# A change to a kernel

A Trainium2 kernel in Tile. Each change is traced through the code before it is run; then its result is given, and at the end why.

## The inputs

From the reference program:

~~~python
kernel_name = 'mk_sandwich_d1_jaxref_r8_e87f48'
~~~

The reference program's inputs, by name, type and shape:

~~~text
L0_attn_hidden_states: float32 [1, 2048, 256]
L0_attn_Wqkv_w: float32 [4096, 256]
L0_attn_Wqkv_b: float32 [4096]
L0_attn_lambda_q1: float32 [128]
L0_attn_lambda_k1: float32 [128]
L0_attn_lambda_q2: float32 [128]
L0_attn_lambda_k2: float32 [128]
L0_attn_subln_w: float32 [256]
L0_attn_out_w: float32 [256, 2048]
L0_attn_out_b: float32 [256]
L0_ffn_SU_ug: float32 [256]
L0_ffn_SU_dp: float32 [1024]
L0_ffn_Wscale_ug: float32 [2048]
L0_ffn_Wscale_dp: float32 [256]
L0_ffn_W_up: float32 [1024, 256]
L0_ffn_W_gate: float32 [1024, 256]
L0_ffn_W_down: float32 [256, 1024]
~~~

## The kernel

This version passes the check below.

~~~python
import math
from contextlib import ExitStack
import concourse.bass as bass
import concourse.tile as tile
from concourse import mybir
from concourse.bass import ts
from concourse.masks import make_causal_mask, make_identity
from concourse._compat import with_exitstack
F32 = mybir.dt.float32
AF = mybir.ActivationFunctionType
ALU = mybir.AluOpType
AX = mybir.AxisListType
PSUM = bass.MemoryType.PSUM
P = 128
S = 2048
HID = 256
H = 16
KV = 8
D = 128
NPAIR = H // 2
NG = KV // 2
INTER = 1024
NT = S // P
NB = S // 512
NFC = INTER // P
EPS = 1e-5
LAMBDA_INIT = 0.8 - 0.6 * math.exp(-0.3 * 1)
SCALE = D ** (-0.5)
MASKED = -1e30
LOWEST = -3e38
C_QKB = 0
C_SUBLN = 24
C_SUUG = 26
C_SUDP = 28
C_WSUG = 36
NCOL = 52
@with_exitstack
def kernel_body(
    ctx: ExitStack,
    tc: tile.TileContext,
    x: bass.AP,
    wqkvT: bass.AP,
    vbias: bass.AP,
    lams: bass.AP,
    outwT: bass.AP,
    outb: bass.AP,
    cols: bass.AP,
    wscale_dp: bass.AP,
    wupT: bass.AP,
    wgateT: bass.AP,
    wdownT: bass.AP,
    had: bass.AP,
    out: bass.AP,
):
    nc = tc.nc
    const = ctx.enter_context(tc.tile_pool(name="const", bufs=1))
    ident = const.tile([P, P], F32, name="ident")
    make_identity(nc, ident)
    mask = const.tile([P, P], F32, name="mask")
    make_causal_mask(nc, mask, MASKED)
    mhalf = const.tile([P, 4], F32, name="mhalf")
    nc.gpsimd.memset(mhalf, -0.5)
    colv = const.tile([P, NCOL], F32, name="colv")
    hadm = const.tile([P, P], F32, name="hadm")
    outb_bc = const.tile([P, HID], F32, name="outb_bc")
    nlam = const.tile([P, 1], F32, name="nlam")
    acc = const.tile([P, NT, HID], F32, name="acc")
    def rstd_of(pool, src, n, tag):
        st = pool.tile([P, 4, 6], F32, tag="st" + tag, name="st" + tag)
        mv = pool.tile([P, 4, 2], F32, tag="mv" + tag, name="mv" + tag)
        for t in range(n):
            nc.vector.bn_stats(st[:, t, :], src[:, t, :])
            nc.vector.bn_aggr(mv[:, t, :], st[:, t, :])
        ve = pool.tile([P, 4], F32, tag="ve" + tag, name="ve" + tag)
        nc.vector.tensor_scalar(ve, mv[:, :, 1], EPS, None, ALU.add)
        rstd = pool.tile([P, 4], F32, tag="rs" + tag, name="rs" + tag)
        nc.gpsimd.tensor_tensor(rstd, ve, mhalf, ALU.pow)
        return mv, rstd
    def normalise(dst, src, mv, rstd, t):
        nc.vector.tensor_scalar(
            dst, src, mv[:, t, 0:1], rstd[:, t : t + 1], ALU.subtract, ALU.mult
        )
    x4 = x.rearrange("(b t p) d -> b p t d", p=P, t=4)
    out4 = out.rearrange("(b t p) d -> b p t d", p=P, t=4)
    with ExitStack() as actx:
        wpool = actx.enter_context(tc.tile_pool(name="wpool", bufs=2))
        xtp = actx.enter_context(tc.tile_pool(name="xtp", bufs=1))
        xnT = xtp.tile([P, 2, S], F32, name="xnT")
        wsrc = wqkvT.rearrange("(c p) o -> p c o", p=P)
        def load_qkv(g, engine, pieces=1):
            wq = wpool.tile([P, 2, 1024], F32, tag="wq", name=f"wq_{g}")
            vb = wpool.tile([P, 256], F32, tag="vb", name=f"vb_{g}")
            step = 512 // pieces
            for lo in range(0, 512, step):
                engine.dma_start(
                    wq[:, :, lo : lo + step], wsrc[:, :, g * 512 + lo : g * 512 + lo + step]
                )
            for lo, at in ((512, 2048 + g * 256), (768, 3072 + g * 256)):
                engine.dma_start(wq[:, :, lo : lo + 256], wsrc[:, :, at : at + 256])
            return wq, vb
        def load_vb(g, vb):
            nc.gpsimd.dma_start(vb, vbias[:, ts(g, 256)].to_broadcast([P, 256]))
        def load_wo(g):
            wo = wpool.tile([P, 2, 2, HID], F32, tag="wo", name=f"wo_{g}")
            nc.gpsimd.dma_start(
                wo.rearrange("p h c o -> p (h c) o"),
                outwT[ts(g, 512), :].rearrange("(k p) o -> p k o", p=P),
            )
            return wo
        def scale_wo(wo):
            for c in range(2):
                nc.vector.tensor_scalar(
                    wo[:, :, c, :],
                    wo[:, :, c, :],
                    colv[:, C_SUBLN + c : C_SUBLN + c + 1],
                    1.0 - LAMBDA_INIT,
                    ALU.mult,
                    ALU.mult,
                )
        qkp = actx.enter_context(tc.tile_pool(name="qkp", bufs=1))
        ep = actx.enter_context(tc.tile_pool(name="ep", bufs=2))
        op = actx.enter_context(tc.tile_pool(name="op", bufs=2))
        sm = actx.enter_context(tc.tile_pool(name="sm", bufs=3))
        ps_s = actx.enter_context(tc.tile_pool(name="ps_s", bufs=2, space=PSUM))
        ps_t = actx.enter_context(tc.tile_pool(name="ps_t", bufs=2, space=PSUM))
        ps_o = actx.enter_context(tc.tile_pool(name="ps_o", bufs=2, space=PSUM))
        def project_heads(g, nb, wq, heads, pairs=range(3), both=True):
            cols4 = ts(nb, 512)
            for j2 in pairs:
                pp = ps_s.tile([P, 1024], F32, tag="sc", name=f"pp_{g}_{nb}_{j2}")
                for h in range(2):
                    j = 2 * j2 + h
                    for c in range(2):
                        nc.tensor.matmul(
                            pp[:, ts(h, 512)],
                            lhsT=wq[:, c, ts(j, P)],
                            rhs=xnT[:, c, cols4],
                            start=(c == 0),
                            stop=(c == 1),
                        )
                for h in range(2):
                    j = 2 * j2 + h
                    col = g * 4 + j if j < 4 else H + g * 2 + j - 4
                    bias = colv[:, C_QKB + col : C_QKB + col + 1]
                    dst = heads[j][:, cols4]
                    if h == 0 or not both:
                        nc.scalar.activation(dst, pp[:, ts(h, 512)], AF.Identity, bias=bias)
                    else:
                        nc.vector.tensor_scalar(dst, pp[:, ts(h, 512)], bias, None, ALU.add)
        def project_values(g, nb, wq, vb, vt):
            pp = ps_s.tile([P, 1024], F32, tag="sc", name=f"pv_{g}_{nb}")
            for t in range(4):
                for c in range(2):
                    nc.tensor.matmul(
                        pp[:, ts(t, 256)],
                        lhsT=xnT[:, c, ts(nb * 4 + t, P)],
                        rhs=wq[:, c, 768:1024],
                        start=(c == 0),
                        stop=(c == 1),
                    )
            nc.vector.tensor_tensor(
                vt[:, ts(nb, 4), :],
                pp.rearrange("p (t e) -> p t e", e=256),
                vb.unsqueeze(1).to_broadcast([P, 4, 256]),
                ALU.add,
            )
        def heads_of(g):
            heads = [qkp.tile([P, S], F32, tag=f"h{j}", name=f"h{j}_{g}") for j in range(6)]
            return heads, qkp.tile([P, NT, 256], F32, tag="v", name=f"v_{g}")
        with tc.tile_pool(name="xin", bufs=4, side="right") as xin, tc.tile_pool(
            name="xsm", bufs=2, side="right"
        ) as xsm, tc.manual_schedule():
            xts = []
            for b in range(NB):
                xt = xin.tile([P, 4, HID], F32, tag="xt", name=f"xt_{b}")
                nc.sync.dma_start(xt, x4[b])
                xts.append(xt)
            wq, vb = load_qkv(0, nc.scalar, pieces=2)
            nc.gpsimd.dma_start(colv, cols)
            load_vb(0, vb)
            heads, vt = heads_of(0)
            lt = xsm.tile([P, 4, D], F32, tag="lt", name="lt", bufs=1)
            def norm_in(b):
                xt = xts[b]
                mv, rstd = rstd_of(xsm, xt, 4, "x")
                for t in range(4):
                    normalise(xt[:, t, :], xt[:, t, :], mv, rstd, t)
            def turn_in(b):
                xt = xts[b]
                pst = [
                    ps_t.tile([P, 512], F32, tag="tp", name=f"pst{c}_{b}") for c in range(2)
                ]
                for t in range(4):
                    for c in range(2):
                        nc.tensor.transpose(
                            pst[c][:, ts(t, P)], xt[:, t, ts(c, P)], ident
                        )
                nc.scalar.copy(xnT[:, 0, ts(b, 512)], pst[0])
                nc.vector.tensor_copy(xnT[:, 1, ts(b, 512)], pst[1])
            norm_in(0)
            turn_in(0)
            for b in range(NB):
                project_heads(0, b, wq, heads, both=False)
                if b + 1 < NB:
                    norm_in(b + 1)
                    turn_in(b + 1)
                project_values(0, b, wq, vb, vt)
            nc.gpsimd.dma_start(
                lt.rearrange("p k d -> p (k d)"), lams.to_broadcast([P, 4 * D])
            )
            nc.gpsimd.dma_start(outb_bc, outb.to_broadcast([P, HID]))
            nc.gpsimd.dma_start(hadm, had)
            wo = load_wo(0)
            lp = xsm.tile([P, 2, D], F32, tag="lp", name="lp", bufs=1)
            ls = xsm.tile([P, 2], F32, tag="ls", name="ls", bufs=1)
            for k in range(2):
                nc.vector.tensor_mul(lp[:, k, :], lt[:, 2 * k, :], lt[:, 2 * k + 1, :])
            nc.vector.tensor_reduce(ls, lp, AX.X, ALU.add)
            le = xsm.tile([P, 2], F32, tag="le", name="le", bufs=1)
            nc.scalar.activation(le, ls, AF.Exp)
            nc.vector.scalar_tensor_tensor(
                nlam, le[:, 1:2], LAMBDA_INIT, le[:, 0:1], ALU.subtract, ALU.subtract
            )
            scale_wo(wo)
            projected = heads[:4], heads[4:], vt
        ffw = ctx.enter_context(tc.tile_pool(name="ffw", bufs=1, side="right"))
        wup = ffw.tile([P, 2, INTER], F32, name="wup")
        wgate = ffw.tile([P, 2, INTER], F32, name="wgate")
        wdown = ffw.tile([P, NFC, HID], F32, name="wdown")
        nc.gpsimd.dma_start(wup, wupT.rearrange("(c p) f -> p c f", p=P))
        nc.gpsimd.dma_start(wgate, wgateT.rearrange("(c p) f -> p c f", p=P))
        nc.gpsimd.dma_start(wdown, wdownT.rearrange("(c p) o -> p c o", p=P))
        def project(g, wq, vb):
            heads, vt = heads_of(g)
            for nb in range(NB):
                project_heads(g, nb, wq, heads)
                project_values(g, nb, wq, vb, vt)
            return heads[:4], heads[4:], vt
        def fold_ffn_weights():
            for w in (wup, wgate):
                sd = ep.tile([P, 2, INTER], F32, tag="e0", name="sd")
                nc.vector.tensor_add(sd[:, 0, :], w[:, 0, :], w[:, 1, :])
                nc.vector.tensor_sub(sd[:, 1, :], w[:, 0, :], w[:, 1, :])
                for c in range(2):
                    pf = ps_s.tile([P, 1024], F32, tag="sc", name="pf")
                    for k in range(2):
                        nc.tensor.matmul(
                            pf[:, ts(k, 512)],
                            lhsT=hadm,
                            rhs=sd[:, c, ts(k, 512)],
                            start=True,
                            stop=True,
                        )
                    nc.vector.tensor_scalar(
                        w[:, c, :],
                        pf,
                        colv[:, C_SUUG + c : C_SUUG + c + 1],
                        1.0 / 16.0,
                        ALU.mult,
                        ALU.mult,
                    )
            src = wdown
            for n, h in enumerate((1, 2, 4)):
                bt = ep.tile([P, NFC, HID], F32, tag=f"e{n % 2}", name=f"bt{n}")
                sv = src.rearrange("p (g two h) o -> p g two (h o)", two=2, h=h)
                dv = bt.rearrange("p (g two h) o -> p g two (h o)", two=2, h=h)
                nc.vector.tensor_add(dv[:, :, 0, :], sv[:, :, 0, :], sv[:, :, 1, :])
                nc.vector.tensor_sub(dv[:, :, 1, :], sv[:, :, 0, :], sv[:, :, 1, :])
                src = bt
            wsd = sm.tile([P, HID], F32, tag="wsd", name="wsd", bufs=1)
            nc.gpsimd.dma_start(wsd, wscale_dp.to_broadcast([P, HID]))
            nc.vector.tensor_scalar(wsd, wsd, 1.0 / 32.0, None, ALU.mult)
            for q in range(2):
                pf = ps_s.tile([P, 1024], F32, tag="sc", name="pfd")
                for k in range(2):
                    nc.tensor.matmul(
                        pf[:, ts(k, 512)],
                        lhsT=hadm,
                        rhs=src[:, 4 * q + 2 * k : 4 * q + 2 * k + 2, :],
                        start=True,
                        stop=True,
                    )
                for k in range(4):
                    j = 4 * q + k
                    nc.vector.scalar_tensor_tensor(
                        wdown[:, j, :],
                        pf[:, ts(k, HID)],
                        colv[:, C_SUDP + j : C_SUDP + j + 1],
                        wsd,
                        ALU.mult,
                        ALU.mult,
                    )
        def softmax(g, i, p, qT, kT):
            n = f"{g}_{i}_{p}"
            L = (i + 1) * P
            nch = (L + 1023) // 1024
            es = [
                ep.tile([P, S], F32, tag=f"e{m}", name=f"e{m}_{n}") for m in range(2)
            ]
            mx = sm.tile([P, 2, 4], F32, tag="mx", name=f"mx_{n}")
            last = sm.tile([P, 2], F32, tag="last", name=f"last_{n}")
            for m in range(2):
                e = es[m]
                k = 0
                best = LOWEST
                for c in range(nch):
                    w = min(1024, L - c * 1024)
                    sc = ps_s.tile([P, 1024], F32, tag="sc", name=f"sc_{n}_{m}_{c}")
                    for lo in range(0, w, 512):
                        ww = min(512, w - lo)
                        nc.tensor.matmul(
                            sc[:, lo : lo + ww],
                            lhsT=qT[2 * p + m][:, ts(i, P)],
                            rhs=kT[m][:, c * 1024 + lo : c * 1024 + lo + ww],
                            start=True,
                            stop=True,
                        )
                    full = w if c < nch - 1 else w - P
                    if full:
                        nc.vector.tensor_scalar(
                            e[:, c * 1024 : c * 1024 + full],
                            sc[:, :full],
                            1.0,
                            best,
                            ALU.mult,
                            ALU.max,
                            accum_out=mx[:, m, k : k + 1],
                        )
                        best = mx[:, m, k : k + 1]
                        k += 1
                    if c == nch - 1:
                        nc.vector.tensor_tensor_reduce(
                            e[:, L - P : L],
                            sc[:, full : full + P],
                            mask,
                            1.0,
                            best,
                            ALU.add,
                            ALU.max,
                            accum_out=last[:, m : m + 1],
                        )
            nb = sm.tile([P, 2], F32, tag="nb", name=f"nb_{n}")
            nc.vector.tensor_scalar(nb, last, -SCALE, None, ALU.mult)
            d = sm.tile([P, 2], F32, tag="d", name=f"d_{n}")
            for m in range(2):
                nc.scalar.activation(
                    es[m][:, :L],
                    es[m][:, :L],
                    AF.Exp,
                    bias=nb[:, m : m + 1],
                    scale=SCALE,
                    accum_out=d[:, m : m + 1],
                )
            r2 = sm.tile([P, 1], F32, tag="r2", name=f"r2_{n}")
            nc.vector.reciprocal(r2, d[:, 1:2])
            cf = sm.tile([P, 1], F32, tag="cf", name=f"cf_{n}")
            nc.vector.scalar_tensor_tensor(cf, d[:, 0:1], nlam, r2, ALU.mult, ALU.mult)
            ed = sm.tile([P, 1], F32, tag="ed", name=f"ed_{n}")
            nc.vector.scalar_tensor_tensor(
                ed, d[:, 0:1], EPS, d[:, 0:1], ALU.mult, ALU.mult
            )
            nc.vector.scalar_tensor_tensor(
                es[0][:, :L], es[1][:, :L], cf, es[0][:, :L], ALU.mult, ALU.add
            )
            return n, i, p, es[0], ed
        def values(n, i, p, e, ed, vt):
            pt = ep.tile([P, NT, P], F32, tag="pt", name=f"pt_{n}")
            po = ps_o.tile([P, HID], F32, tag="o", name=f"po_{n}")
            groups = [
                list(range(k, min(k + 4, i + 1))) for k in range(0, i + 1, 4)
            ]
            def flip(gr):
                tp = ps_t.tile([P, 512], F32, tag="tp", name=f"tp_{n}_{gr[0]}")
                for a, kc in enumerate(gr):
                    nc.tensor.transpose(tp[:, ts(a, P)], e[:, ts(kc, P)], ident)
                w = len(gr) * P
                nc.scalar.copy(
                    pt[:, gr[0] : gr[-1] + 1, :].rearrange("p k q -> p (k q)"), tp[:, :w]
                )
            flip(groups[0])
            for a, gr in enumerate(groups):
                if a + 1 < len(groups):
                    flip(groups[a + 1])
                for kc in gr:
                    nc.tensor.matmul(
                        po,
                        lhsT=pt[:, kc, :],
                        rhs=vt[:, kc, :],
                        start=(kc == 0),
                        stop=(kc == i),
                    )
            osb = op.tile([P, HID], F32, tag="osb", name=f"osb_{n}")
            nc.scalar.copy(osb, po)
            junk = op.tile([P, HID], F32, tag="junk", name=f"junk_{n}")
            ss = sm.tile([P, 1], F32, tag="ss", name=f"ss_{n}")
            nc.scalar.activation(junk, osb, AF.Square, accum_out=ss)
            u = sm.tile([P, 1], F32, tag="u", name=f"u_{n}")
            nc.vector.scalar_tensor_tensor(u, ss, 1.0 / 256.0, ed, ALU.mult, ALU.add)
            f = sm.tile([P, 1], F32, tag="f", name=f"f_{n}")
            nc.gpsimd.tensor_tensor(f, u, mhalf[:, 0:1], ALU.pow)
            return n, i, p, osb, f
        def output(g, n, i, p, osb, f, wo):
            pt = ps_o.tile([P, HID], F32, tag="o", name=f"pot_{n}")
            for c in range(2):
                nc.tensor.transpose(pt[:, ts(c, P)], osb[:, ts(c, P)], ident)
            oT = op.tile([P, HID], F32, tag="oT", name=f"oT_{n}")
            nc.scalar.copy(oT, pt)
            po = ps_o.tile([P, HID], F32, tag="o", name=f"pout_{n}")
            for c in range(2):
                nc.tensor.matmul(
                    po,
                    lhsT=oT[:, ts(c, P)],
                    rhs=wo[:, p, c, :],
                    start=(c == 0),
                    stop=(c == 1),
                )
            before = outb_bc if g == 0 and p == 0 else acc[:, i, :]
            nc.vector.scalar_tensor_tensor(
                acc[:, i, :], po, f, before, ALU.mult, ALU.add
            )
        for g in range(NG):
            qT, kT, vt = projected if g == 0 else project(g, wq, vb)
            wo_g = wo
            if g + 1 < NG:
                wq, vb = load_qkv(g + 1, nc.scalar)
                load_vb(g + 1, vb)
                wo = load_wo(g + 1)
                scale_wo(wo)
            if g == 1:
                fold_ffn_weights()
            units = [(i, p) for i in range(NT) for p in range(2)]
            scored = valued = None
            for u in [*units, None, None]:
                new = softmax(g, *u, qT, kT) if u else None
                done = values(*scored, vt) if scored else None
                if valued:
                    output(g, *valued, wo_g)
                scored, valued = new, done
    fp = ctx.enter_context(tc.tile_pool(name="fp", bufs=2))
    fs = ctx.enter_context(tc.tile_pool(name="fs", bufs=3))
    ps_f = ctx.enter_context(tc.tile_pool(name="ps_f", bufs=2, space=PSUM))
    ps_x = ctx.enter_context(tc.tile_pool(name="ps_x", bufs=2, space=PSUM))
    ps_d = ctx.enter_context(tc.tile_pool(name="ps_d", bufs=2, space=PSUM))
    xrs = []
    for b in range(NB):
        xr = fp.tile([P, 4, HID], F32, tag="xr", name=f"xr_{b}", bufs=NB)
        nc.sync.dma_start(xr, x4[b])
        xrs.append(xr)
    def front(b):
        xr = xrs[b]
        y = acc[:, ts(b, 4), :]
        mv, rstd = rstd_of(fs, y, 4, "a")
        for t in range(4):
            normalise(y[:, t, :], y[:, t, :], mv, rstd, t)
        nc.vector.tensor_add(xr, xr, y)
        mv, rstd = rstd_of(fs, xr, 4, "b")
        xnT = fp.tile([P, 2, 512], F32, tag="xnT", name=f"fxnT_{b}")
        tps = [
            ps_x.tile([P, 512], F32, tag="tx", name=f"tx{c}_{b}") for c in range(2)
        ]
        for t in range(4):
            normalise(y[:, t, :], xr[:, t, :], mv, rstd, t)
            for c in range(2):
                nc.tensor.transpose(tps[c][:, ts(t, P)], y[:, t, ts(c, P)], ident)
        for c in range(2):
            nc.scalar.copy(xnT[:, c, :], tps[c])
        return xnT
    def hidden(b, xnT):
        hT = fp.tile([P, NFC, 512], F32, tag="hT", name=f"hT_{b}")
        for fc in range(NFC):
            pg = ps_f.tile([P, 512], F32, tag="pg", name=f"pg_{b}_{fc}")
            pu = ps_f.tile([P, 512], F32, tag="pu", name=f"pu_{b}_{fc}")
            for w, ps in ((wgate, pg), (wup, pu)):
                for c in range(2):
                    nc.tensor.matmul(
                        ps,
                        lhsT=w[:, c, ts(fc, P)],
                        rhs=xnT[:, c, :],
                        start=(c == 0),
                        stop=(c == 1),
                    )
            wsu = colv[:, C_WSUG + fc : C_WSUG + fc + 1]
            wsg = colv[:, C_WSUG + NFC + fc : C_WSUG + NFC + fc + 1]
            sg = fs.tile([P, 512], F32, tag="sg", name=f"sg_{b}_{fc}")
            nc.scalar.activation(sg, pg, AF.Sigmoid, scale=wsg)
            nc.vector.scalar_tensor_tensor(sg, pg, wsg, sg, ALU.mult, ALU.mult)
            nc.vector.scalar_tensor_tensor(hT[:, fc, :], pu, wsu, sg, ALU.mult, ALU.mult)
        return hT
    def back(b, hT):
        y = fp.tile([P, 4, HID], F32, tag="y", name=f"y_{b}")
        for t in range(4):
            pd = ps_d.tile([P, HID], F32, tag="pd", name=f"pd_{b}_{t}")
            for fc in range(NFC):
                nc.tensor.matmul(
                    pd,
                    lhsT=hT[:, fc, ts(t, P)],
                    rhs=wdown[:, fc, :],
                    start=(fc == 0),
                    stop=(fc == NFC - 1),
                )
            nc.scalar.copy(y[:, t, :], pd)
        mv, rstd = rstd_of(fs, y, 4, "c")
        for t in range(4):
            normalise(y[:, t, :], y[:, t, :], mv, rstd, t)
        nc.vector.tensor_add(y, y, xrs[b])
        nc.sync.dma_start(out4[b], y)
    ready = front(0)
    for b in range(NB):
        hT = hidden(b, ready)
        if b + 1 < NB:
            ready = front(b + 1)
        back(b, hT)
def _hadamard(n):
    import numpy as np
    h = np.ones((1, 1), np.float32)
    while len(h) < n:
        h = np.block([[h, h], [h, -h]])
    return np.ascontiguousarray(h, dtype=np.float32)
def kernel(**inputs):
    import numpy as np
    import concourse.bacc as bacc
    from concourse.bass_utils import run_bass_kernel_spmd
    a = {k: np.asarray(v) for k, v in inputs.items()}
    at, ff = "L0_attn_", "L0_ffn_"
    def columns(v):
        return v.reshape(-1, P).T
    def row(*vs):
        return np.ascontiguousarray(np.concatenate([v.reshape(1, -1) for v in vs], axis=1))
    xin = a[at + "hidden_states"]
    qkvb = a[at + "Wqkv_b"]
    nqk = (H + KV) * D
    arrays = {
        "x": xin.reshape(S, HID),
        "wqkvT": a[at + "Wqkv_w"].T,
        "vbias": row(qkvb[nqk:]),
        "lams": row(*(a[at + "lambda_" + n] for n in ("q1", "k1", "q2", "k2"))),
        "outwT": a[at + "out_w"].T,
        "outb": row(a[at + "out_b"]),
        "cols": np.concatenate(
            [
                columns(v)
                for v in (
                    qkvb[:nqk],
                    a[at + "subln_w"],
                    a[ff + "SU_ug"],
                    a[ff + "SU_dp"],
                    a[ff + "Wscale_ug"],
                )
            ],
            axis=1,
        ),
        "wscale_dp": row(a[ff + "Wscale_dp"]),
        "wupT": a[ff + "W_up"].T,
        "wgateT": a[ff + "W_gate"].T,
        "wdownT": a[ff + "W_down"].T,
        "had": _hadamard(P),
    }
    nc = bacc.Bacc("TRN2", target_bir_lowering=False, num_devices=1)
    feeds, args = {}, []
    for name, v in arrays.items():
        v = np.ascontiguousarray(v)
        feeds[f"in_{name}"] = v
        args.append(
            nc.dram_tensor(f"in_{name}", v.shape, mybir.dt.from_np(v.dtype), kind="ExternalInput").ap()
        )
    args.append(nc.dram_tensor("out_0", (S, HID), F32, kind="ExternalOutput").ap())
    with tile.TileContext(nc) as tc:
        kernel_body(tc, *args)
    r = run_bass_kernel_spmd(nc, [feeds], core_ids=[0])
    return r.results[0]["out_0"].reshape(xin.shape)
~~~

## The check

Each version is built for the chip and then run in the instruction-level simulator with its race detector on. The run must end, and the outputs must be finite and agree with the reference within bounds. A version can fail by a data race, a semaphore race, a deadlock, NaN or inf, wrong values, a read of memory that it has not written, or a refusal by the build. The simulator fills memory that was never written with NaN and refuses most reads of bytes that still belong to an earlier tile. Tile gives a tile its slot at its first write; tiles of one tag take their slots in the order in which the code first writes them, while other ready work may be reordered; a deadlock over slots is found when the kernel is built. The race detector takes semaphore waits and drains, with what follows from them, as order. Queue order serves between TensorE's matmuls and transposes, except in the row-tile case below; on another engine it does not order a compute instruction's write after an earlier compute instruction's read, whatever the distance. It also counts as data races, when nothing orders them, two engines on one PSUM bank and 32-partition quadrant, reads included; two matmuls from different row tiles of one tiling mode into one bank and quadrant; and two Pool instructions in which different Q7 cores both read or both write the same 16 partitions, the cores being counted from each operand's start partition. A wait on an engine's compute instruction covers its earlier compute instructions. Most reads of SBUF or PSUM bytes last written under another tensor's name are refused, padding included.

## Change 1, to the kernel above

~~~diff
--- before.py
+++ after.py
@@ -26,6 +26,7 @@
 EPS = 1e-5
 LAMBDA_INIT = 0.8 - 0.6 * math.exp(-0.3 * 1)
 SCALE = D ** (-0.5)
+LAG = 2
 MASKED = -1e30
 LOWEST = -3e38
 C_QKB = 0
@@ -88,8 +89,8 @@
         xnT = xtp.tile([P, 2, S], F32, name="xnT")
         wsrc = wqkvT.rearrange("(c p) o -> p c o", p=P)
         def load_qkv(g, engine, pieces=1):
-            wq = wpool.tile([P, 2, 1024], F32, tag="wq", name=f"wq_{g}")
-            vb = wpool.tile([P, 256], F32, tag="vb", name=f"vb_{g}")
+            wq = wpool.tile([P, 2, 1024], F32, tag="wq", name=f"wq_{g}", bufs=1)
+            vb = wpool.tile([P, 256], F32, tag="vb", name=f"vb_{g}", bufs=1)
             step = 512 // pieces
             for lo in range(0, 512, step):
                 engine.dma_start(
@@ -121,8 +122,8 @@
         ep = actx.enter_context(tc.tile_pool(name="ep", bufs=2))
         op = actx.enter_context(tc.tile_pool(name="op", bufs=2))
         sm = actx.enter_context(tc.tile_pool(name="sm", bufs=3))
-        ps_s = actx.enter_context(tc.tile_pool(name="ps_s", bufs=2, space=PSUM))
-        ps_t = actx.enter_context(tc.tile_pool(name="ps_t", bufs=2, space=PSUM))
+        ps_s = actx.enter_context(tc.tile_pool(name="ps_s", bufs=3, space=PSUM))
+        dram = actx.enter_context(tc.tile_pool(name="dram", bufs=4, space=bass.MemoryType.DRAM))
         ps_o = actx.enter_context(tc.tile_pool(name="ps_o", bufs=2, space=PSUM))
         def project_heads(g, nb, wq, heads, pairs=range(3), both=True):
             cols4 = ts(nb, 512)
@@ -187,16 +188,16 @@
                     normalise(xt[:, t, :], xt[:, t, :], mv, rstd, t)
             def turn_in(b):
                 xt = xts[b]
-                pst = [
-                    ps_t.tile([P, 512], F32, tag="tp", name=f"pst{c}_{b}") for c in range(2)
-                ]
+                pst = ps_s.tile([P, 1024], F32, tag="sc", name=f"pst_{b}").rearrange(
+                    "p (c q) -> p c q", c=2
+                )
                 for t in range(4):
                     for c in range(2):
                         nc.tensor.transpose(
-                            pst[c][:, ts(t, P)], xt[:, t, ts(c, P)], ident
+                            pst[:, c, ts(t, P)], xt[:, t, ts(c, P)], ident
                         )
-                nc.scalar.copy(xnT[:, 0, ts(b, 512)], pst[0])
-                nc.vector.tensor_copy(xnT[:, 1, ts(b, 512)], pst[1])
+                nc.scalar.copy(xnT[:, 0, ts(b, 512)], pst[:, 0])
+                nc.vector.tensor_copy(xnT[:, 1, ts(b, 512)], pst[:, 1])
             norm_in(0)
             turn_in(0)
             for b in range(NB):
@@ -211,11 +212,12 @@
             nc.gpsimd.dma_start(outb_bc, outb.to_broadcast([P, HID]))
             nc.gpsimd.dma_start(hadm, had)
             wo = load_wo(0)
-            lp = xsm.tile([P, 2, D], F32, tag="lp", name="lp", bufs=1)
             ls = xsm.tile([P, 2], F32, tag="ls", name="ls", bufs=1)
             for k in range(2):
-                nc.vector.tensor_mul(lp[:, k, :], lt[:, 2 * k, :], lt[:, 2 * k + 1, :])
-            nc.vector.tensor_reduce(ls, lp, AX.X, ALU.add)
+                nc.vector.tensor_mul(lt[:, 2 * k, :], lt[:, 2 * k, :], lt[:, 2 * k + 1, :])
+            nc.vector.tensor_reduce(
+                ls, lt.rearrange("p (k two) d -> p k two d", two=2)[:, :, 0, :], AX.X, ALU.add
+            )
             le = xsm.tile([P, 2], F32, tag="le", name="le", bufs=1)
             nc.scalar.activation(le, ls, AF.Exp)
             nc.vector.scalar_tensor_tensor(
@@ -362,33 +364,41 @@
             nc.vector.scalar_tensor_tensor(
                 es[0][:, :L], es[1][:, :L], cf, es[0][:, :L], ALU.mult, ALU.add
             )
-            return n, i, p, es[0], ed
-        def values(n, i, p, e, ed, vt):
-            pt = ep.tile([P, NT, P], F32, tag="pt", name=f"pt_{n}")
+            return turn(n, i, p, es[0], es[1], ed)
+        def turn(n, i, p, e, x, ed):
+            nk = i + 1
+            ng = (nk + 1) // 2
+            xv = x[:, : 256 * ng].rearrange("p (g a c r) -> p r g a c", a=4, g=ng, r=2)
+            ev = e[:, : 256 * ng].rearrange("p (g r a c) -> p r g a c", g=ng, r=2, a=4)
+            for r in range(2):
+                n_r = (nk + 1 - r) // 2
+                if n_r:
+                    nc.vector.transpose(xv[:, r, :n_r], ev[:, r, :n_r])
+            dr = dram.tile([NT // 2, 4, 32, 4, 64], F32, tag="dr", name=f"dr_{n}")
+            nc.sync.dma_start(
+                dr[:ng].rearrange("g b q a w -> (b q) g (a w)"),
+                x[:, : 256 * ng].rearrange("p (g w) -> p g w", g=ng),
+            )
+            pt = ep.tile([P, S], F32, tag="pt", name=f"pt_{n}", bufs=3)
+            for a in range(4):
+                nc.sync.dma_start(
+                    pt[ts(a, 32), : 256 * ng].rearrange("p (k w) -> p k w", w=64),
+                    dr[:ng, :, :, a, :].rearrange("g b q w -> q (g b) w"),
+                )
+            return n, i, p, pt, ed
+        def values(n, i, p, pt, ed, vt):
             po = ps_o.tile([P, HID], F32, tag="o", name=f"po_{n}")
-            groups = [
-                list(range(k, min(k + 4, i + 1))) for k in range(0, i + 1, 4)
-            ]
-            def flip(gr):
-                tp = ps_t.tile([P, 512], F32, tag="tp", name=f"tp_{n}_{gr[0]}")
-                for a, kc in enumerate(gr):
-                    nc.tensor.transpose(tp[:, ts(a, P)], e[:, ts(kc, P)], ident)
-                w = len(gr) * P
-                nc.scalar.copy(
-                    pt[:, gr[0] : gr[-1] + 1, :].rearrange("p k q -> p (k q)"), tp[:, :w]
-                )
-            flip(groups[0])
-            for a, gr in enumerate(groups):
-                if a + 1 < len(groups):
-                    flip(groups[a + 1])
-                for kc in gr:
-                    nc.tensor.matmul(
-                        po,
-                        lhsT=pt[:, kc, :],
-                        rhs=vt[:, kc, :],
-                        start=(kc == 0),
-                        stop=(kc == i),
-                    )
+            nk = i + 1
+            ng = (nk + 1) // 2
+            ptv = pt[:, : 256 * ng].rearrange("p (g q r) -> p g r q", q=P, r=2)
+            for kc in range(nk):
+                nc.tensor.matmul(
+                    po,
+                    lhsT=ptv[:, kc // 2, kc % 2, :],
+                    rhs=vt[:, kc, :],
+                    start=(kc == 0),
+                    stop=(kc == i),
+                )
             osb = op.tile([P, HID], F32, tag="osb", name=f"osb_{n}")
             nc.scalar.copy(osb, po)
             junk = op.tile([P, HID], F32, tag="junk", name=f"junk_{n}")
@@ -428,14 +438,15 @@
                 scale_wo(wo)
             if g == 1:
                 fold_ffn_weights()
-            units = [(i, p) for i in range(NT) for p in range(2)]
-            scored = valued = None
-            for u in [*units, None, None]:
-                new = softmax(g, *u, qT, kT) if u else None
-                done = values(*scored, vt) if scored else None
+            units = [(i, p) for k in range(NT // 2) for i in (NT - 1 - k, k) for p in range(2)]
+            turned, valued = [None] * LAG, None
+            for u in [*units, *[None] * (LAG + 1)]:
+                turned.append(softmax(g, *u, qT, kT) if u else None)
+                ripe = turned.pop(0)
+                done = values(*ripe, vt) if ripe else None
                 if valued:
                     output(g, *valued, wo_g)
-                scored, valued = new, done
+                valued = done
     fp = ctx.enter_context(tc.tile_pool(name="fp", bufs=2))
     fs = ctx.enter_context(tc.tile_pool(name="fs", bufs=3))
     ps_f = ctx.enter_context(tc.tile_pool(name="ps_f", bufs=2, space=PSUM))
~~~

### Trace

**1. The hunks in order.**
- `LAG = 2`: new constant.
- `load_qkv`: tags `wq` and `vb` go to `bufs=1`.
- Pools: `ps_s` goes to `bufs=3`; `ps_t` is removed; a DRAM pool `dram` with `bufs=4` is added.
- `turn_in`: `pst` becomes one `sc` tile viewed as [P, 2, 512].
- Lambda: `lp` is removed; the products go in place into `lt`, and the reduce reads a strided view.
- `softmax` ends in `turn`: two `nc.vector.transpose` from `es[0]` into `es[1]`, a DMA `es[1]` → `dr`, four DMAs `dr` → `pt` (tag `pt`, `bufs=3`).
- `values`: `flip` is gone, along with its PE transposes, its ScalarE copies and their waits; the matmuls read a strided `ptv`.
- Main loop: units run in the order i = 15, 0, 14, 1, …, and `values` lags by 2.

**2. PSUM.** An `sc` tile is 4 KiB, or 2 banks, so 3 slots take 6 banks. Tag `o` takes 2 banks. The total is 8 of 8. In `turn_in`, `pst[:, 0]` is the first bank and `pst[:, 1]` the second, so the ScalarE and VectorE copies read different banks. Both halves are fully written by the eight transposes.

**3. SBUF, KiB per partition, attention phase.**
- const: 0.5×3 + 1 + 16 + about 0.3 = 18.8
- wpool: `wq` 8, `vb` 1, `wo` 8 = 17 (26 before)
- `xnT` 16; qkp 48 + 16 = 64
- ep: e0 16, e1 16, pt 24 = 56 (48 before)
- op 6; sm about 2; ffw 24

The sum is about 204, roughly 1 KiB below the passing version, since 9 are freed and 8 added. In the `xin` phase `lp` frees a further 1 KiB. Both totals shrink, so no byte sum is needed.

**4. Does `wq`/`vb` with one slot close a cycle?** `load_qkv(g + 1, nc.scalar)` must wait for the last reader of `wq_g`. Those readers are the matmuls in `project(g, …)`, written earlier in the code. They need only `sc` slots and ScalarE/VectorE evacuations that are also earlier. `vb_g` is last read in `project_values`, before `load_vb(g + 1)`. No cycle forms.

**5. Lambda.** `tensor_mul(lt[:, 2k], lt[:, 2k], lt[:, 2k+1])` overlaps its output exactly with its first input. The view `[:, :, 0, :]` picks rows 0 and 2, shape [P, 2, 128], reduced to [P, 2]. These are the same values as `lp` held.

**6. Slots under the lag.** The trips run S(u0); S(u1); S(u2), V(u0); S(u3), V(u1), O(u0).
- `pt`: S(u3) needs a fourth tile, and V(u0) released one on the trip before. Three slots suffice.
- `ed`, with sm `bufs=3`: written in S(u) and read in V(u) two trips later, so three are live. `ed_u3` takes the slot of `ed_u0`, which V(u0) has already read.
- `osb` (2 slots) and `f` keep a lag of one.
- e0/e1 are released after the transposes and the first DMA.
- `dr` is a tile of the DRAM pool, which has `bufs=4`.

There is no deadlock over slots. `acc[:, i]` still sees p = 0 before p = 1, because p is the innermost loop of `units`.

**7. Layout of `turn`, even nk (i = 15, ng = 8).** The Trainium skill, "VectorE: DVE Perf Modes", says the VectorE transpose works on independent 32×32 blocks, SBUF to SBUF, which fits these operands.
- Source column: g·256 + r·128 + a·32 + c, which is key chunk kc = 2g + r, key a·32 + c.
- Destination column: g·256 + a·64 + c·2 + r.
- After the transpose, partition b·32 + k′ and column (g, a, q′, r) hold e[query b·32 + q′, key kc·128 + a·32 + k′].
- `dr[g, b, k′, a, w]` takes these with w = 2q′ + r.
- The second DMAs put that at `pt` partition a·32 + k′, column g·256 + b·64 + 2q′ + r = g·256 + 2·query + r.
- `ptv[:, g, r, :]` is therefore [key, query] with step 2, the correct `lhsT`.

Each transpose operand is written with three free dims, and all DMA dtypes are F32 on both sides. Tile orders the DRAM write before the four reads through the tile `dr`. How the builder treats the strided transpose output is not printed.

**8. Even nk: who wrote `x[:, :256*ng]`?** For i = 15, L = 2048 = 256·8. `softmax` wrote `es[1][:, :L]`, and both transposes run with `n_r` = 8. The DMA reads only written bytes. This covers u0 and u1.

**9. Odd nk: does the first DMA read past what was written?** Take u2 = (i = 0, p = 0): nk = 1, ng = 1, L = 128.
- r = 0: `n_r` = (1+1−0)//2 = 1. It reads `e[:, 0:128]` and writes the even columns 0, 2, …, 254 of `x`.
- r = 1: `n_r` = (1+1−1)//2 = 0, so `if n_r:` skips it.
- `softmax` wrote `es[1][:, 0:128]` only.
- The odd columns 129, 131, …, 255 of `e1_0_0_0` have no writer.
- The DMA source `x[:, : 256 * ng]` is columns 0–255 in full, so it reads those 64 columns on all 128 partitions.

**10. What do those bytes hold?** Tag `e1` has 2 slots. u0 and u1 filled both across all 2048 columns; `fold_ffn_weights` comes only at g = 1. So u2 takes a slot last written as `e1_0_15_0` or `e1_0_15_1`. The check refuses most reads of bytes last written under another name, padding included. No memset or other line in `softmax` or `turn` covers them.

**11. Middle and last trips.** For i = 14: nk = 15, ng = 8, L = 1920, r = 1 has `n_r` = 7, so the odd columns 1921–2047 are unwritten. Every even i shows the same gap. The last unit, i = 7, has nk = 8 and is clean. `values` runs `kc` in `range(nk)` and never uses the stale half, so the arithmetic would be right. The fault is the read itself.

**12. Neighbours.** On VectorE the r = 0 transpose overwrites `es[1]` after `scalar_tensor_tensor` read it, and Tile tracks that write-after-read. The two transposes write interleaved, disjoint elements. The SP queue carries only plain copies, with short descriptor counts (256-byte runs, 32 per partition at most).

**13. Weighing.** Space, slots and layout close in steps 2–7. A build refusal of the strided transpose is not shown by any printed line. The read in steps 9–10 is certain on every schedule, at the third unit of g = 0, in the DMA from `es[1]` into `dr`. The forecast is a refused read of bytes that still belong to an earlier `e1` tile.

Verdict before the run: it reads memory that it has not written, or goes out of bounds (chance of passing: 5 in 100).

### Result

The version read memory that it had not written, or went out of bounds.

~~~text
RuntimeError: Attempt to read data for sbuf tensor e1_0_0_0_497 (id: 75) accessed memory that's potentially conflicting with
  - e1_0_15_0_411 (line 300, id: 55)
~~~

## Trying a fix

Steps 9 and 10 found this fault: the message's `e1_0_0_0` is u2's `x`, and `e1_0_15_0` is u0's tile in that slot. A repair can write the last group's odd columns whenever `nk` is odd, before the DMA into `dr`.

~~~diff
--- before.py
+++ after.py
@@ -375,4 +375,6 @@
                 if n_r:
                     nc.vector.transpose(xv[:, r, :n_r], ev[:, r, :n_r])
+            if nk % 2:
+                nc.vector.memset(xv[:, 1, ng - 1], 0.0)
             dr = dram.tile([NT // 2, 4, 32, 4, 64], F32, tag="dr", name=f"dr_{n}")
             nc.sync.dma_start(
~~~

For odd `nk` the r = 0 transpose fills the even columns, the r = 1 transpose the earlier groups' odd columns, and the memset the last 128 odd columns. The DMA then reads only bytes of its own tile, and `values` never uses the zeros. No space or slot count changes. The memset overwrites `es[1]` after its last read, which Tile tracks. The remaining risk is a fault in the DRAM round trip that the early stop hid. Chance of passing: 85 in 100.

The patched version passed the check.

The run confirms that giving the last group's odd columns a writer ends the refusal, and that no second fault was hidden behind it; the patched version was not run on a chip. The patch puts defined zeros in those columns and keeps the whole change. By the code no value that `values` uses differs, so the patch only quiets the check. It adds one small VectorE memset per unit with odd `nk`, 16 for each g. Zeroing the missing chunk of `es[0]` and transposing it too is another place.

## Why change 1 failed

The rule is the check's own: most reads of bytes last written under another tensor's name are refused, this DMA's among them, padding included, whether or not a later line uses the value. Before the change, `flip` and the matmuls in `values` took only chunks kc ≤ i, all of which `softmax` had written. By the code only the checker objects: the stale words are copied into `pt` columns that `for kc in range(nk)` never reads (chip not run).

The trace in hindsight. Steps 9 and 10 decided it; the 64 odd columns 129–255 recount correctly. The message settles step 10's open choice: the slot was that of u0's tile.

Step 12's "256-byte runs, 32 per partition at most" holds only for the four DMAs into `pt`; the DMA into `dr` has 1024-byte runs, 8 per partition at most.

Step 7 left the builder's handling of the strided transpose open; the build accepted it, and the patched version bears out the layout in the simulator only. Step 11's claim that the failing version's arithmetic would be right was not run. Step 4 placed the readers of `wq_g` in `project(g, …)`; at g = 0 `project` is not called, and they are the `project_heads` and `project_values` calls of the `xin` block, which are also earlier, so its conclusion stands. The trace named no second fault, and the run showed none.

To carry over. When a change packs chunks in pairs and rounds the count up, as in `ng = (nk + 1) // 2`, run an odd count by hand and check that every column of the padded range that a DMA or any other instruction reads has a writer under that tile's name, even if nothing later uses it.
